# End-of-program ordering of the token-shift carry copies in the SP queue of a hand-synchronised macaron block (local-attention FFN, causal attention, FFN)

A Trainium2 kernel in raw Bass, reviewed for correctness before it was run.

## The reference

~~~python
import numpy as np
import jax
import jax.numpy as jnp
def _softmax(x, axis=-1):
    return jax.nn.softmax(x, axis=axis)
def _gelu(x):
    return jax.nn.gelu(x, approximate=True)
def _silu(x):
    return jax.nn.silu(x)
def _sigmoid(x):
    return jax.nn.sigmoid(x)
def _layernorm(x, axis=-1, eps=1e-05):
    m = jnp.mean(x, axis=axis, keepdims=True)
    v = jnp.var(x, axis=axis, keepdims=True)
    return (x - m) / jnp.sqrt(v + eps)
def _scatter_add(tgt, idx, src, axis=0):
    return tgt.at[idx].add(src)
def _segment_sum(src, seg, n):
    return jax.ops.segment_sum(src, seg, n)
kernel_name = 'mk_macaron_d1_jaxref_r8_261d13'
def setup_inputs(seed: int=0):
    np.random.seed(seed)
    _w = jnp.asarray
    def _L0_attn_setup():
        import jax, jax.numpy as jnp
        import numpy as np
        D_HEAD = 64
        MASK_FILL = -1000000.0
        key = jax.random.key(seed)
        ks = jax.random.split(key, 5)
        batch, seq, d_model, n_heads, d_head = (4, 256, 128, 16, D_HEAD)
        bound_qkv = float(np.sqrt(6.0 / (d_model + n_heads * d_head)))
        bound_out = float(np.sqrt(6.0 / (d_head + n_heads * d_model)))
        return {'resid': jax.random.normal(ks[0], (batch, seq, d_model), dtype=jnp.float32), 'W_Q': jax.random.uniform(ks[1], (d_model, n_heads, d_head), jnp.float32, -bound_qkv, bound_qkv), 'W_K': jax.random.uniform(ks[2], (d_model, n_heads, d_head), jnp.float32, -bound_qkv, bound_qkv), 'W_V': jax.random.uniform(ks[3], (d_model, n_heads, d_head), jnp.float32, -bound_qkv, bound_qkv), 'W_out': jax.random.uniform(ks[4], (d_head, n_heads, d_model), jnp.float32, -bound_out, bound_out), 'b_out': jnp.zeros((d_model,), dtype=jnp.float32)}
    _L0_attn_in = _L0_attn_setup()
    def _L0_ffn_setup():
        import jax, jax.numpy as jnp
        import numpy as np
        DIM = 128
        DEPTH = 2
        HEADS = 8
        DIM_HEAD = 64
        WINDOW = 64
        INNER = HEADS * DIM_HEAD
        HID = int(DIM * 4 * 2 / 3)
        B, N = (2, 1024)
        QK_SCALE = 8.0
        def shift_token(t):
            t1, t2 = jnp.split(t, 2, axis=-1)
            t2 = jnp.pad(t2, ((0, 0), (1, 0), (0, 0)))[:, :-1]
            return jnp.concatenate([t1, t2], axis=-1)
        def l2norm(t):
            return t / jnp.clip(jnp.linalg.norm(t, axis=-1, keepdims=True), 1e-12)
        def rotate_half(x):
            x1, x2 = jnp.split(x, 2, axis=-1)
            return jnp.concatenate([-x2, x1], axis=-1)
        def rotary_xpos(q, k):
            n = q.shape[-2]
            half_idx = jnp.arange(0, DIM_HEAD, 2, dtype=jnp.float32)
            inv_freq = 1.0 / 10000.0 ** (half_idx / DIM_HEAD)
            t = jnp.arange(n, dtype=jnp.float32)
            freqs = t[:, None] * inv_freq[None, :]
            freqs = jnp.concatenate([freqs, freqs], axis=-1)
            base = (half_idx + 0.4 * DIM_HEAD) / (1.4 * DIM_HEAD)
            power = (t - n // 2) / float(WINDOW // 2)
            scale = base[None, :] ** power[:, None]
            scale = jnp.concatenate([scale, scale], axis=-1)
            cos, sin = (jnp.cos(freqs), jnp.sin(freqs))
            q = q * cos * scale + rotate_half(q) * sin * scale
            k = k * cos / scale + rotate_half(k) * sin / scale
            return (q, k)
        def local_attention(q, k, v):
            b, h, n, d = q.shape
            w = n // WINDOW
            bq = q.reshape(b, h, w, WINDOW, d) * QK_SCALE
            bk = k.reshape(b, h, w, WINDOW, d)
            bv = v.reshape(b, h, w, WINDOW, d)
            def look_around(t):
                p = jnp.pad(t, ((0, 0), (0, 0), (1, 0), (0, 0), (0, 0)))
                return jnp.concatenate([p[:, :, :w], p[:, :, 1:]], axis=3)
            bk, bv = (look_around(bk), look_around(bv))
            bt = jnp.arange(n).reshape(w, WINDOW)
            btp = jnp.pad(bt, ((1, 0), (0, 0)), constant_values=-1)
            btk = jnp.concatenate([btp[:w], btp[1:]], axis=1)
            sim = jnp.einsum('bhwid,bhwjd->bhwij', bq, bk)
            i = bt[:, :, None]
            j = btk[:, None, :]
            mask = (i < j) | (i > j + WINDOW) | (j == -1)
            sim = jnp.where(mask, -jnp.finfo(sim.dtype).max, sim)
            attn = jax.nn.softmax(sim, axis=-1)
            out = jnp.einsum('bhwij,bhwjd->bhwid', attn, bv)
            return out.reshape(b, h, n, d)
        def _layer(x, wqkv, qs, ksc, wo, lg, lb, w1, b1, w2, b2):
            b, n, _ = x.shape
            h = shift_token(x)
            qkv = h @ wqkv
            q, k, v = jnp.split(qkv, 3, axis=-1)
            to_heads = lambda t: t.reshape(b, n, HEADS, DIM_HEAD).transpose(0, 2, 1, 3)
            q, k, v = (to_heads(q), to_heads(k), to_heads(v))
            q = l2norm(q) * qs
            k = l2norm(k) * ksc
            q, k = rotary_xpos(q, k)
            o = local_attention(q, k, v)
            o = o.transpose(0, 2, 1, 3).reshape(b, n, INNER)
            x = x + o @ wo
            h = shift_token(x)
            mu = h.mean(-1, keepdims=True)
            var = h.var(-1, keepdims=True)
            h = (h - mu) / jnp.sqrt(var + 1e-05) * lg + lb
            h = h @ w1 + b1
            a, g = jnp.split(h, 2, axis=-1)
            h = a * jax.nn.gelu(g, approximate=False)
            x = x + h @ w2 + b2
            return x
        key = jax.random.key(seed)
        ks = jax.random.split(key, 6)
        return {'x': jax.random.normal(ks[0], (B, N, DIM), jnp.float32), 'wqkv': jax.random.normal(ks[1], (DEPTH, DIM, 3 * INNER), jnp.float32) * 0.02, 'q_scale': jnp.ones((DEPTH, DIM_HEAD), jnp.float32), 'k_scale': jnp.ones((DEPTH, DIM_HEAD), jnp.float32), 'wo': jax.random.normal(ks[2], (DEPTH, INNER, DIM), jnp.float32) * 0.02, 'ln_g': jnp.ones((DEPTH, DIM), jnp.float32), 'ln_b': jnp.zeros((DEPTH, DIM), jnp.float32), 'w1': jax.random.normal(ks[3], (DEPTH, DIM, 2 * HID), jnp.float32) * 0.02, 'b1': jnp.zeros((DEPTH, 2 * HID), jnp.float32), 'w2': jax.random.normal(ks[4], (DEPTH, HID, DIM), jnp.float32) * 0.02, 'b2': jnp.zeros((DEPTH, DIM), jnp.float32)}
    _L0_ffn_in = _L0_ffn_setup()
    _d = {'L0_attn_resid': _L0_attn_in['resid'], 'L0_attn_W_Q': _L0_attn_in['W_Q'], 'L0_attn_W_K': _L0_attn_in['W_K'], 'L0_attn_W_V': _L0_attn_in['W_V'], 'L0_attn_W_out': _L0_attn_in['W_out'], 'L0_attn_b_out': _L0_attn_in['b_out'], 'L0_ffn_wqkv': _L0_ffn_in['wqkv'], 'L0_ffn_q_scale': _L0_ffn_in['q_scale'], 'L0_ffn_k_scale': _L0_ffn_in['k_scale'], 'L0_ffn_wo': _L0_ffn_in['wo'], 'L0_ffn_ln_g': _L0_ffn_in['ln_g'], 'L0_ffn_ln_b': _L0_ffn_in['ln_b'], 'L0_ffn_w1': _L0_ffn_in['w1'], 'L0_ffn_b1': _L0_ffn_in['b1'], 'L0_ffn_w2': _L0_ffn_in['w2'], 'L0_ffn_b2': _L0_ffn_in['b2']}
    _x0 = _d['L0_attn_resid']
    _d['L0_attn_resid'] = jax.random.normal(jax.random.fold_in(jax.random.key(seed), 1), (4, 1024, 128), dtype=_x0.dtype)
    del _x0
    return _d
def reference(L0_attn_resid, L0_attn_W_Q, L0_attn_W_K, L0_attn_W_V, L0_attn_W_out, L0_attn_b_out, L0_ffn_wqkv, L0_ffn_q_scale, L0_ffn_k_scale, L0_ffn_wo, L0_ffn_ln_g, L0_ffn_ln_b, L0_ffn_w1, L0_ffn_b1, L0_ffn_w2, L0_ffn_b2):
    def _L0_attn_ref(resid, W_Q, W_K, W_V, W_out, b_out):
        import jax, jax.numpy as jnp
        import numpy as np
        D_HEAD = 64
        MASK_FILL = -1000000.0
        seq = resid.shape[1]
        d_head = W_Q.shape[-1]
        q = jnp.einsum('bsd,dhk->bshk', resid, W_Q)
        k = jnp.einsum('bsd,dhk->bshk', resid, W_K)
        v = jnp.einsum('bsd,dhk->bshk', resid, W_V)
        scores = jnp.einsum('bqhk,bkhd->bhqd', q, k.astype(q.dtype)) if False else jnp.einsum('bqhc,bshc->bhqs', q, k)
        scores = scores / jnp.sqrt(jnp.asarray(d_head, dtype=scores.dtype))
        causal_mask = jnp.triu(jnp.ones((seq, seq), dtype=bool), k=1)
        scores = jnp.where(causal_mask, MASK_FILL, scores)
        probs = jax.nn.softmax(scores, axis=-1)
        z = jnp.einsum('bhqs,bshc->bqhc', probs, v)
        out = jnp.einsum('bqhc,chd->bqd', z, W_out) + b_out
        return out
    def _L0_ffn_ref(x, wqkv, q_scale, k_scale, wo, ln_g, ln_b, w1, b1, w2, b2):
        import jax, jax.numpy as jnp
        import numpy as np
        DIM = 128
        DEPTH = 2
        HEADS = 8
        DIM_HEAD = 64
        WINDOW = 64
        INNER = HEADS * DIM_HEAD
        HID = int(DIM * 4 * 2 / 3)
        B, N = (2, 1024)
        QK_SCALE = 8.0
        def shift_token(t):
            t1, t2 = jnp.split(t, 2, axis=-1)
            t2 = jnp.pad(t2, ((0, 0), (1, 0), (0, 0)))[:, :-1]
            return jnp.concatenate([t1, t2], axis=-1)
        def l2norm(t):
            return t / jnp.clip(jnp.linalg.norm(t, axis=-1, keepdims=True), 1e-12)
        def rotate_half(x):
            x1, x2 = jnp.split(x, 2, axis=-1)
            return jnp.concatenate([-x2, x1], axis=-1)
        def rotary_xpos(q, k):
            n = q.shape[-2]
            half_idx = jnp.arange(0, DIM_HEAD, 2, dtype=jnp.float32)
            inv_freq = 1.0 / 10000.0 ** (half_idx / DIM_HEAD)
            t = jnp.arange(n, dtype=jnp.float32)
            freqs = t[:, None] * inv_freq[None, :]
            freqs = jnp.concatenate([freqs, freqs], axis=-1)
            base = (half_idx + 0.4 * DIM_HEAD) / (1.4 * DIM_HEAD)
            power = (t - n // 2) / float(WINDOW // 2)
            scale = base[None, :] ** power[:, None]
            scale = jnp.concatenate([scale, scale], axis=-1)
            cos, sin = (jnp.cos(freqs), jnp.sin(freqs))
            q = q * cos * scale + rotate_half(q) * sin * scale
            k = k * cos / scale + rotate_half(k) * sin / scale
            return (q, k)
        def local_attention(q, k, v):
            b, h, n, d = q.shape
            w = n // WINDOW
            bq = q.reshape(b, h, w, WINDOW, d) * QK_SCALE
            bk = k.reshape(b, h, w, WINDOW, d)
            bv = v.reshape(b, h, w, WINDOW, d)
            def look_around(t):
                p = jnp.pad(t, ((0, 0), (0, 0), (1, 0), (0, 0), (0, 0)))
                return jnp.concatenate([p[:, :, :w], p[:, :, 1:]], axis=3)
            bk, bv = (look_around(bk), look_around(bv))
            bt = jnp.arange(n).reshape(w, WINDOW)
            btp = jnp.pad(bt, ((1, 0), (0, 0)), constant_values=-1)
            btk = jnp.concatenate([btp[:w], btp[1:]], axis=1)
            sim = jnp.einsum('bhwid,bhwjd->bhwij', bq, bk)
            i = bt[:, :, None]
            j = btk[:, None, :]
            mask = (i < j) | (i > j + WINDOW) | (j == -1)
            sim = jnp.where(mask, -jnp.finfo(sim.dtype).max, sim)
            attn = jax.nn.softmax(sim, axis=-1)
            out = jnp.einsum('bhwij,bhwjd->bhwid', attn, bv)
            return out.reshape(b, h, n, d)
        def _layer(x, wqkv, qs, ksc, wo, lg, lb, w1, b1, w2, b2):
            b, n, _ = x.shape
            h = shift_token(x)
            qkv = h @ wqkv
            q, k, v = jnp.split(qkv, 3, axis=-1)
            to_heads = lambda t: t.reshape(b, n, HEADS, DIM_HEAD).transpose(0, 2, 1, 3)
            q, k, v = (to_heads(q), to_heads(k), to_heads(v))
            q = l2norm(q) * qs
            k = l2norm(k) * ksc
            q, k = rotary_xpos(q, k)
            o = local_attention(q, k, v)
            o = o.transpose(0, 2, 1, 3).reshape(b, n, INNER)
            x = x + o @ wo
            h = shift_token(x)
            mu = h.mean(-1, keepdims=True)
            var = h.var(-1, keepdims=True)
            h = (h - mu) / jnp.sqrt(var + 1e-05) * lg + lb
            h = h @ w1 + b1
            a, g = jnp.split(h, 2, axis=-1)
            h = a * jax.nn.gelu(g, approximate=False)
            x = x + h @ w2 + b2
            return x
        for l in range(DEPTH):
            x = _layer(x, wqkv[l], q_scale[l], k_scale[l], wo[l], ln_g[l], ln_b[l], w1[l], b1[l], w2[l], b2[l])
        return x
    x = L0_attn_resid
    x = x + 0.5 * _L0_ffn_ref(_layernorm(x, axis=-1), L0_ffn_wqkv, L0_ffn_q_scale, L0_ffn_k_scale, L0_ffn_wo, L0_ffn_ln_g, L0_ffn_ln_b, L0_ffn_w1, L0_ffn_b1, L0_ffn_w2, L0_ffn_b2)
    x = x + _L0_attn_ref(_layernorm(x, axis=-1), L0_attn_W_Q, L0_attn_W_K, L0_attn_W_V, L0_attn_W_out, L0_attn_b_out)
    x = x + 0.5 * _L0_ffn_ref(_layernorm(x, axis=-1), L0_ffn_wqkv, L0_ffn_q_scale, L0_ffn_k_scale, L0_ffn_wo, L0_ffn_ln_g, L0_ffn_ln_b, L0_ffn_w1, L0_ffn_b1, L0_ffn_w2, L0_ffn_b2)
    return x
_drawn_inputs = setup_inputs
def setup_inputs(seed=0):
    import zlib
    import numpy as np
    out = dict(_drawn_inputs(seed))
    spreads = {'L0_attn_b_out': (0.0, 0.291),
     'L0_ffn_q_scale': (1.0, 0.6),
     'L0_ffn_k_scale': (1.0, 0.6),
     'L0_ffn_ln_g': (1.0, 0.6),
     'L0_ffn_ln_b': (0.0, 0.8),
     'L0_ffn_b1': (0.0, 0.8),
     'L0_ffn_b2': (0.0, 0.1)}
    factors = {'L0_attn_W_Q': 7.044,
     'L0_attn_W_K': 7.121,
     'L0_ffn_wqkv': 3.353,
     'L0_ffn_wo': 3.331,
     'L0_ffn_w1': 5.301,
     'L0_ffn_w2': 5.221}
    for name, (base, spread) in spreads.items():
        noise = np.random.default_rng([zlib.crc32(name.encode()), seed]).standard_normal(out[name].shape)
        drawn = base * np.exp(spread * noise) if base else spread * noise
        out[name] = jnp.asarray(drawn.astype(out[name].dtype))
    for name, factor in factors.items():
        out[name] = (out[name] * factor).astype(out[name].dtype)
    return out
~~~

## The kernel before

This version failed with a semaphore race:

~~~text
SemaphoreRace: The program ends on core 0 but no engine of the core is ordered after these semaphore increments. Wait for each on core 0 before the program ends (a plain Pool drain also waits for Pool's own DMAs):
  semaphore $150 carry_copied: SP (I-378) (incremented it to 512)
~~~

Parts that the change does not touch are left out, as marked.

~~~python
from contextlib import ExitStack
import concourse.bass as bass
from concourse import mybir
F32 = mybir.dt.float32
BF16 = mybir.dt.bfloat16
ACT = mybir.ActivationFunctionType
ALU = mybir.AluOpType
AX = mybir.AxisListType
P = 128
BANK = 512
GROUP = BANK // P
LN_EPS = 1e-5
NORM_FLOOR = 1e-24
MASKED = -1e30
def build_program(nc, x_in, wq_t, wk_t, wv, w_out, b_out, wqkv, qk_scale, wo, ln_g, ln_b,
                  w1, b1, w2, b2, rot_cos, rot_sin, local_mask, not_first, causal_mask, identity,
                  out):
    B, TOKENS, DIM = x_in.shape
    T = TOKENS // P
    DEPTH, _, INNER3 = wqkv.shape
    INNER = INNER3 // 3
    DH = qk_scale.shape[3]
    HEADS = INNER // DH
    PAIRS = HEADS // 2
    HID = w2.shape[1]
    HC = (HID + P - 1) // P
    HROWS = [min(P, HID - P * j) for j in range(HC)]
    NT = DEPTH * T
    W = P // 2
    AH = wq_t.shape[1]
    ADH = wq_t.shape[0]
    APAIRS = AH // 2
    CAUSAL_SCALE = float(ADH) ** -0.5
    assert DIM == P and DH == W and ADH == W and B * P == BANK and INNER == BANK
    with ExitStack() as ctx:
        def sb(name, shape, dt=F32, at=ctx):
            return at.enter_context(nc.sbuf_tensor(name, shape, dt))
        def sem(name):
            return ctx.enter_context(nc.semaphore(name))
# ... lines 40 to 50 left out
        scale_row = sb("scale_row", [P, DEPTH, 2, DH])
        cos_t = sb("cos_t", [P, NT, 2, DH])
        sin_t = sb("sin_t", [P, NT, 2, DH])
        lmask = sb("lmask", [P, NT, P], BF16)
        notfirst = sb("notfirst", [P, 2, NT])
        cmask = sb("cmask", [P, P], BF16)
        minus_half = sb("minus_half", [P, 2 * HEADS])
# ... lines 58 to 64 left out
        local = ExitStack()
        y = sb("y", [P, B, NT + T, P], at=local)
        a_in = sb("a_in", [P, B, P], at=local)
        h_t = sb("h_t", [P, B, P], at=local)
# ... lines 69 to 111 left out
        def bank(name, n=1):
            return ctx.enter_context(nc.psum_tensor(name, [P, n * BANK], F32))
# ... lines 114 to 125 left out
        names = """bias_in ln_stats ln_aggr ln_veps ln_rstd ln_out
            a_copied a_turned h_saved h_ready qk_made v_made squared summed clamped normed_r qk_normed
            rot_sin_done rot_cos_done rotated q_turned k_turned q_ready k_kept k_ready v_kept v_ready
            s_made max_ready exp_done rinv_ready p_ready p_turned pt_lo pt_hi z_made z_ready o_made
            y1_ready first_row h2_copied carry_copied c_stats c_agg c_eps c_rstd hn_ready t3_made
            hn_t_ready w1_copied gv_made gelu_done u_done w2_made bias_added y2_done
            m_made ca_stats ca_aggr ca_veps ca_rstd ca_xn ca_turned ca_xn_t m_copied
            ca_proj ca_q_ready ca_v_ready ca_s ca_max ca_exp ca_pt ca_pt_dve ca_pt_act ca_pv
            ca_rinv_ready ca_r_made ca_rt_ready ca_z_ready ca_o ca_x_added""".split()
        S = {n: sem(n) for n in names}
# ... lines 136 to 138 left out
        def live(i, lag):
            return not isinstance(i, int) or lag <= i < NT + lag
        def stack(eng, body):
            for i in range(4):
                body(i, True)
            with eng.Fori(4, NT - 1) as i:
                body(i, True)
            for i in range(NT - 1, NT + 3):
                body(i, False)
        def wide_banks(j):
            return ((ps_s[:, 0:BANK], ps_s[:, BANK:2 * BANK]), (ps_w, ps_z), (ps_v, ps_t))[j]
        def pe_stack(pe, p):
            def turn_tile(i):
                pe.wait_ge(S["a_copied"], 48 * (NT * p + i + 1))
                for b in range(B):
                    mm = pe.transpose(ps_v[:, P * b:P * b + P], a_in[:, b, :], ident[:])
                mm.then_inc(S["a_turned"], 1)
            def body(i, more):
                step = NT * p + i
                nA, nB, mC, mD = step * B, (step - 1) * B, step - 2, step - 3
                def project_qk(k):
# ... lines 160 to 237 left out
                def turn_hidden():
                    pe.wait_ge(S["hn_ready"], mC + 1)
                    pe.wait_ge(S["q_ready"], nA + B - 2 if live(i, 0) else NT * (p + 1) * B)
                    for b in range(B):
                        mm = pe.transpose(ps_t[:, P * b:P * b + P], hn[:, b, :], ident[:])
# ... lines 243 to 311 left out
        def act_stack(act, p):
            sc = nc.scalar
            def place_tile(i):
                act.wait_ge(S["a_turned"], NT * p + i + 1)
                src = ps_v[:, :].rearrange("p (b t) -> p b t", b=B)
                sc.copy(h_t[:, :, 1:P], src[:, :, 1:P])
                sc.activation(h_t[:, :, 0], src[:, :, 0], ACT.Copy, scale=notfirst[:, 0, bass.ds(i, 1)])\
                  .then_inc(S["h_ready"], 1)
            def body(i, more):
                step = NT * p + i
                nA, nB, mC = step * B, (step - 1) * B, step - 2
                def square(k):
# ... lines 324 to 411 left out
        def dve_stack(dve, p):
            v = nc.vector
            def body(i, more):
                step = NT * p + i
                nA, nB, mC, mD = step * B, (step - 1) * B, step - 2, step - 3
                def sum_squares(k):
# ... lines 418 to 457 left out
                def add_attention(k, ib):
                    b, tile = (k - 1) % B, i - 1 if k else i - 2
                    dve.wait_ge(S["o_made"], ib + 1)
                    if k == 1 and live(i, 2):
                        dve.wait_ge(S["bias_added"], mC + 1)
                        dve.wait_ge(S["h2_copied"], 32 * (mC + 1))
                        dve.wait_ge(S["carry_copied"], 16 * (mC + 1))
                    v.tensor_tensor(y1[:, b, :], y[:, b, tile, :], ps_w[:, 0:P],
                                    ALU.add).then_inc(S["y1_ready"], 1)
# ... lines 467 to 568 left out
        def pool_stack(pool, p):
            g = nc.gpsimd
            def body(i, more):
                step = NT * p + i
                nA, nB, mC = step * B, (step - 1) * B, step - 2
                def power(k):
# ... lines 575 to 587 left out
                def take_attention():
                    pool.wait_ge(S["y1_ready"], (mC + 1) * B)
                    wait(pool, S["carry_copied"], 16 * mC)
                    wait(pool, S["hn_ready"], mC)
                    g.tensor_tensor(h2[0:1, :, W:P], carry[:, :, :],
# ... lines 593 to 617 left out
        HALF = T // 2
        UNITS = 2 * T
# ... lines 620 to 624 left out
        EV = groups_before(T) // 2
# ... lines 626 to 780 left out
            def q_out(n, par, g):
                act.wait_ge(S["ca_proj"], 1 + 6 * n + g + 1)
                sc.activation(qm[:, par, g // 2, BANK * (g % 2):BANK * (g % 2) + BANK], ps_w[:, :],
                              ACT.Copy, scale=CAUSAL_SCALE).then_inc(S["ca_q_ready"], 1)
            def spread_out(n, half):
                act.wait_ge(S["ca_r_made"], 1 + 2 * n + half + 1)
                sc.copy(ca_rt[:, :], ps_w[:, :]).then_inc(S["ca_rt_ready"], 1)
            def start(b, n):
                act.wait_ge(S["ca_turned"], 1 + b + 1)
                sc.copy(xn_t[:, :], ps_qk[:, :]).then_inc(S["ca_xn_t"], 1)
                for g in range(4):
                    q_out(n, 0, g)
            def pair_body(b, pair, n, par, ahead, tail):
                for i in range(T):
                    for h in range(2):
                        act.wait_ge(S["ca_max"], UNITS * n + 2 * i + h + 1)
                        sc.activation(ca_p[:, i % 2, h, 0:(i + 1) * P], (ps_qk, ps_s)[h][:, 0:(i + 1) * P],
                                      ACT.Exp, bias=ca_nmax[:, par, i, h:h + 1],
                                      accum_out=ca_rsum[:, par, i, h:h + 1]).then_inc(S["ca_exp"], 1)
                        if i == 3 and h == 0 and ahead:
                            q_out(n + 1, 1 - par, 0)
                        if i == 4 and h == 0 and ahead:
                            q_out(n + 1, 1 - par, 1)
                        if i:
                            evacuate(n, i - 1, h)
                        elif tail:
                            evacuate(n - 1, T - 1, h)
                    if i == 1 and tail:
                        spread_out(n - 1, 1)
                    if i == 4 and ahead:
                        q_out(n + 1, 1 - par, 2)
                    if i == 5:
                        spread_out(n, 0)
                    if i == 6 and ahead:
                        q_out(n + 1, 1 - par, 3)
            def flush(b, n):
                for h in range(2):
                    evacuate(n - 1, T - 1, h)
                spread_out(n - 1, 1)
            causal(act, start, pair_body, flush)
        def dve_causal(dve):
            v = nc.vector
            dve.wait_ge(S["m_made"], AH - 3)
            for h, done in ((0, "ca_x_added"), (3, "ca_pt_dve"), (6, "ca_z_ready")):
                h1 = min(h + 3, 2 * GROUP)
                v.tensor_copy(m_sb[:, 2 * GROUP + h:2 * GROUP + h1, :], ps_s[:, P * h:P * h1])\
                 .then_inc(S[done], 1)
            def evacuate(n, i, h):
                for g in range(groups(i)):
                    k = groups_before(i, h, g)
                    if k % 2 == 0:
                        dve.wait_ge(S["ca_pt"], 2 * EV * n + k + 1)
                        k1 = min(i + 1, GROUP * g + GROUP)
                        v.tensor_copy(ca_pt[:, i % 2, h, GROUP * g:k1, :], ps_v[:, 0:P * (k1 - GROUP * g)])\
                         .then_inc(S["ca_pt_dve"], 1)
            def v_out(n, par, g):
                dve.wait_ge(S["ca_proj"], 1 + 6 * n + g + 1)
                v.tensor_copy(va[:, par, GROUP * (g - 4):GROUP * (g - 3), :], ps_w[:, :])\
                 .then_inc(S["ca_v_ready"], 1)
            def invert(n, par, half):
                dve.wait_ge(S["ca_exp"], 1 + UNITS * n + UNITS // 2 * (half + 1))
                wait(dve, S["ca_r_made"], 1 + 2 * n + half)
                sums = ca_rsum[:, par, HALF * half:HALF * half + HALF, :]
                v.reciprocal(ca_rinv[:, :, :, :], sums.unsqueeze(3).broadcast_to([P, HALF, 2, W]))\
                 .then_inc(S["ca_rinv_ready"], 1)
            def z_out(n, half):
                dve.wait_ge(S["ca_rt_ready"], 2 * n + half + 1)
                dve.wait_ge(S["ca_pv"], T * n + HALF * (half + 1))
                v.tensor_tensor(ca_z[:, :], ps_z[:, :], ca_rt[:, :], ALU.mult).then_inc(S["ca_z_ready"], 1)
            def x_add(b, n, half):
                dve.wait_ge(S["ca_o"], 2 * n + half + 1)
                dve.wait_ge(S["ca_x_added"], 1 + 2 * n + half)
                tiles = x[:, bass.ds(b, 1), HALF * half:HALF * half + HALF, :]
                v.tensor_tensor(tiles, tiles, ps_w[:, :], ALU.add).then_inc(S["ca_x_added"], 1)
            def start(b, n):
                for t in range(T):
                    st = v.bn_stats(stats[:, t, :], x[:, bass.ds(b, 1), t, :])
                st.then_inc(S["ca_stats"], 1)
                dve.wait_ge(S["ca_stats"], b + 1)
                v.memset(spare[:, :], 0.0)
                for t in range(T):
                    st = v.bn_aggr(mv[:, t, :], stats[:, t, :])
                st.then_inc(S["ca_aggr"], 1)
                dve.wait_ge(S["ca_rstd"], b + 1)
                dve.wait_ge(S["ca_turned"], 1 + b)
                for t in range(T):
                    st = v.tensor_scalar(xn[:, t, :], x[:, bass.ds(b, 1), t, :], mv[:, t, 0:1],
                                         rstd[:, t:t + 1], ALU.subtract, ALU.mult)
                st.then_inc(S["ca_xn"], 1)
                for g in (4, 5):
                    v_out(n, 0, g)
            def pair_body(b, pair, n, par, ahead, tail):
                for i in range(T):
                    for h in range(2):
                        dve.wait_ge(S["ca_s"], UNITS * n + 2 * i + h + 1)
                        v.tensor_reduce(ca_nmax[:, par, i, h:h + 1], (ps_qk, ps_s)[h][:, 0:(i + 1) * P],
                                        AX.X, ALU.max, negate=True).then_inc(S["ca_max"], 1)
                        if i:
                            evacuate(n, i - 1, h)
                        elif tail:
                            evacuate(n - 1, T - 1, h)
                        if i == 7 and h == 0 and ahead:
                            v_out(n + 1, 1 - par, 4)
                    if i == 0 and tail:
                        invert(n - 1, 1 - par, 1)
                    if i == 1 and tail:
                        z_out(n - 1, 1)
                    if i == 2 and tail:
                        x_add(b, n - 1, 1)
                    if i == 4:
                        invert(n, par, 0)
                    if i == 5:
                        z_out(n, 0)
                    if i == 6:
                        x_add(b, n, 0)
                    if i == 7 and ahead:
                        v_out(n + 1, 1 - par, 5)
            def flush(b, n):
                for h in range(2):
                    evacuate(n - 1, T - 1, h)
                invert(n - 1, 1, 1)
                z_out(n - 1, 1)
                x_add(b, n - 1, 1)
            causal(dve, start, pair_body, flush)
        def pool_causal(pool):
            g = nc.gpsimd
            def start(b, n):
                pool.wait_ge(S["ca_aggr"], b + 1)
                g.tensor_tensor(veps[:, :], mv[:, :, 1], eps_t[:, :], ALU.add).then_inc(S["ca_veps"], 1)
                pool.wait_ge(S["ca_veps"], b + 1)
                g.tensor_tensor(rstd[:, :], veps[:, :], minus_half[:, 0:T], ALU.pow).then_inc(S["ca_rstd"], 1)
            with pool.Fori(0, B) as b:
                start(b, APAIRS * b)
        def sp_stack(sp, p):
            def fetch_tile(i):
                step = NT * p + i
                wait(sp, S["a_turned"], step)
                before = i - 1 if not isinstance(i, int) or i else 0
                for dst, src in ((a_in[:, :, 0:W], y[:, :, i, 0:W]),
                                 (a_in[1:P, :, W:P], y[0:P - 1, :, i, W:P]),
                                 (a_in[0:1, :, W:P], y[P - 1:P, :, before, W:P])):
                    sp.dma_start(dst, src).then_inc(S["a_copied"], 16)
            def body(i, more):
                step = NT * p + i
                mC = step - 2
                if isinstance(i, int) and i == 0:
                    sp.wait_ge(S["ln_out"], T * (p + 1))
                    fetch_tile(0)
                if more:
                    fetch_tile(i + 1)
                if live(i, 2):
                    lay = (i - 2) // T
                    lay = lay if isinstance(lay, int) else sp.snap(lay)
                    wait(sp, S["gv_made"], mC * HC)
                    sp.dma_start(w1_cur[:, :], w1[bass.ds(lay, 1), :, :].rearrange("l k n -> k (l n)"))\
                      .then_inc(S["w1_copied"], 16)
                    sp.wait_ge(S["y1_ready"], (mC + 1) * B)
                    sp.wait_ge(S["first_row"], mC + 1)
                    sp.dma_start(h2[:, :, 0:W], y1[:, :, 0:W]).then_inc(S["h2_copied"], 16)
                    sp.dma_start(h2[1:P, :, W:P], y1[0:P - 1, :, W:P]).then_inc(S["h2_copied"], 16)
                    sp.dma_start(carry[:, :, :], y1[P - 1:P, :, W:P]).then_inc(S["carry_copied"], 16)
            stack(sp, body)
        def sp_causal(sp):
            def start(b, n):
                sp.wait_ge(S["ca_exp"], 1 + UNITS * n)
                sp.wait_ge(S["ca_z_ready"], 1 + 2 * n)
                sp.wait_ge(S["ca_proj"], 1 + 6 * n)
                sp.dma_start(m_cur[:, 0, :, :], m_sb[:, 0:2, :]).then_inc(S["m_copied"], 16)
            def pair_body(b, pair, n, par, ahead, tail):
                if ahead:
                    sp.wait_ge(S["ca_proj"], 1 + 6 * n + 1)
                    sp.dma_start(m_cur[:, 1 - par, :, :], m_sb[:, bass.ds(2 * pair + 2, 2), :])\
                      .then_inc(S["m_copied"], 16)
            causal(sp, start, pair_body, lambda b, n: None)
        block = ctx.enter_context(nc.Block())
        @block.sync
        def _(sp):
            sp.dma_start(x[:, :, :, :], x_in.rearrange("b (t p) d -> p b t d", p=P)).then_inc(x_loaded, 16)
            for dst, src in ((ident[:, :], identity), (wqkv_sb[:, :, :], wqkv.rearrange("l k n -> k l n")),
                             (wo_sb[:, :, :, :], wo.rearrange("l (j k) n -> k l j n", k=P)),
                             (g_col[:, :], ln_g), (b_col[:, :], ln_b), (b1_col[:, :, :, :], b1),
                             (b2_row[:, :, :], b2), (bout_row[:, :], b_out), (scale_row[:, :, :, :], qk_scale),
                             (notfirst[:, :, :], not_first), (probs[:, 0, 0:2, :], local_mask),
                             (probs[:, 1, 0, :], causal_mask)):
                sp.dma_start(dst, src).then_inc(const_loaded, 16)
            for j in range(HC):
                sp.dma_start(w2_sb[0:HROWS[j], :, j, :],
                             w2[:, P * j:P * j + HROWS[j], :].rearrange("l k n -> k l n")).then_inc(const_loaded, 16)
            for lay in range(DEPTH):
                for table, base in ((cos_t, rot_cos), (sin_t, rot_sin)):
                    sp.dma_start(table[:, lay * T:lay * T + T, :, :],
                                 base.rearrange("(t p) c d -> p t c d", p=P)).then_inc(const_loaded, 16)
            sp_stack(sp, 0)
            sp.wait_ge(stack_done, 1)
            for dst, src in ((wq_sb[:, :, :], wq_t), (wk_sb[:, :, :], wk_t), (wv_sb[:, :], wv),
                             (wout_sb[:, :, :], w_out)):
                sp.dma_start(dst, src).then_inc(heads_loaded, 16)
            sp_causal(sp)
            sp_stack(sp, 1)
            sp.wait_ge(stack_done, 2)
            sp.dma_start(out.rearrange("b (t p) d -> p b t d", p=P), x[:, :, :, :]).then_inc(stored, 16)
            sp.wait_ge(stored, 16)
        CONSTS = 16 * (12 + HC + 2 * DEPTH)
        @block.tensor
        def _(pe):
            pe.wait_ge(tables_ready, 1)
            pe_stack(pe, 0)
            pe_causal(pe)
            pe_stack(pe, 1)
        @block.scalar
        def _(act):
            act.wait_ge(tables_ready, 1)
            act.wait_ge(q_zeroed, 2)
            act_stack(act, 0)
            act_causal(act)
            act.wait_ge(q_zeroed, 4)
            act_stack(act, 1)
        @block.vector
        def _(dve):
            v = nc.vector
            dve.wait_ge(const_loaded, CONSTS)
            v.tensor_copy(ident_bf[:, :], ident[:, :])
            v.tensor_copy(cmask[:, :], probs[:, 1, 0, :])
            masks = lmask[:, :, :].rearrange("p (l t) k -> p l t k", l=DEPTH)
            for lay in range(DEPTH):
                v.tensor_copy(masks[:, lay, 0, :], probs[:, 0, 0, :])
                v.tensor_copy(masks[:, lay, 1:T, :],
                              probs[:, 0, 1, :].unsqueeze(1).broadcast_to([P, T - 1, P]))
                half = DH // 2
                tiles = slice(lay * T, lay * T + T)
                v.tensor_tensor(cos_t[:, tiles, :, :], cos_t[:, tiles, :, :],
                                scale_row[:, lay, :, :].unsqueeze(1).broadcast_to([P, T, 2, DH]), ALU.mult)
                for lo, hi in ((0, half), (half, 0)):
                    last = v.tensor_tensor(sin_t[:, tiles, :, lo:lo + half], sin_t[:, tiles, :, lo:lo + half],
                                           scale_row[:, lay, :, hi:hi + half].unsqueeze(1)
                                           .broadcast_to([P, T, 2, half]), ALU.mult)
            last.then_inc(tables_ready, 1)
            dve.wait_ge(tables_ready, 1)
            dve.wait_ge(x_loaded, 16)
            for p in range(2):
                dve_enter(dve, p)
                dve_stack(dve, p)
                dve.wait_ge(S["y2_done"], NT * (p + 1))
                v.scalar_tensor_tensor(x[:, :, :, :], y[:, :, NT:NT + T, :], 0.5, x[:, :, :, :],
                                       ALU.mult, ALU.add).then_inc(stack_done, 1)
                dve.wait_ge(stack_done, p + 1)
                if p == 0:
                    dve_causal(dve)
                    dve.wait_ge(S["ca_x_added"], 1 + 2 * APAIRS * B)
        @block.gpsimd
        def _(pool):
            g = nc.gpsimd
            g.memset(minus_half[:, :], -0.5)
            g.memset(eps_t[:, :], LN_EPS).then_inc(powers_ready, 1)
            pool.wait_ge(powers_ready, 1)
            pool.wait_ge(tables_ready, 1)
            for p in range(2):
                if p == 1:
                    pool.wait_ge(S["ca_x_added"], 1 + 2 * APAIRS * B)
                g.memset(q_t[0:W, :, 1:HEADS:2, :], 0.0).then_inc(q_zeroed, 1)
                pool.wait_ge(q_zeroed, 2 * p + 1)
                g.memset(q_t[W:P, :, 0:HEADS:2, :], 0.0).then_inc(q_zeroed, 1)
                pool.wait_ge(q_zeroed, 2 * p + 2)
                pool_enter(pool, p)
                pool_stack(pool, p)
                if p == 0:
                    pool.wait_ge(stack_done, 1)
                    pool_causal(pool)
def kernel(L0_attn_resid, L0_attn_W_Q, L0_attn_W_K, L0_attn_W_V, L0_attn_W_out, L0_attn_b_out,
           L0_ffn_wqkv, L0_ffn_q_scale, L0_ffn_k_scale, L0_ffn_wo, L0_ffn_ln_g, L0_ffn_ln_b,
           L0_ffn_w1, L0_ffn_b1, L0_ffn_w2, L0_ffn_b2):
    import numpy as np
    import concourse.bacc as bacc
    from concourse import mybir as mb
    from concourse.bass_utils import run_bass_kernel_spmd
    f = np.float32
    batches, tokens, dim = L0_attn_resid.shape
    depth, inner3 = L0_ffn_wqkv.shape[0], L0_ffn_wqkv.shape[2]
    dh = L0_ffn_q_scale.shape[1]
    hid = L0_ffn_w2.shape[1]
    heads, adh = L0_attn_W_Q.shape[1:]
    half_idx = np.arange(0, dh, 2, dtype=f)
    inv_freq = (f(1.0) / f(10000.0) ** (half_idx / f(dh))).astype(f)
    t = np.arange(tokens, dtype=f)
    freqs = t[:, None] * inv_freq[None, :]
    power = (t - f(tokens // 2)) / f(dh // 2)
    xpos = ((half_idx + f(0.4 * dh)) / f(1.4 * dh))[None, :].astype(f) ** power[:, None]
    cos, sin = np.cos(freqs), np.sin(freqs)
    pair = lambda a, b: np.concatenate([a, b], axis=1)
    rot_cos = np.stack([8 * pair(cos * xpos, cos * xpos), pair(cos / xpos, cos / xpos)], 1).astype(f)
    rot_sin = np.stack([8 * pair(-sin * xpos, sin * xpos), pair(-sin / xpos, sin / xpos)], 1).astype(f)
    w = dim // 2
    i, j = np.arange(w)[:, None], np.arange(w)[None, :]
    own, before = np.where(j <= i, 0.0, MASKED), np.where(j >= i, 0.0, MASKED)
    nothing = np.full((w, w), MASKED)
    second = np.concatenate([before, own], axis=1)
    masks = np.stack([np.concatenate([np.concatenate([own, nothing], 1), second], 0),
                      np.concatenate([np.concatenate([own, before], 1), second], 0)], 1).astype(f)
    i, j = np.arange(dim)[:, None], np.arange(dim)[None, :]
    not_first = np.ones((dim, 2, depth, tokens // dim), f)
    not_first[dim // 2:, 0, :, 0] = 0.0
    not_first[:, 1, :, 0] = 0.0
    rows = lambda a: np.broadcast_to(a, (dim, *a.shape))
    b1 = np.zeros((depth, 2, -(-hid // dim) * dim), f)
    b1[:, :, :hid] = np.asarray(L0_ffn_b1).reshape(depth, 2, hid)
    arrays = {
        "x_in": L0_attn_resid,
        "wq_t": np.transpose(L0_attn_W_Q, (2, 1, 0)),
        "wk_t": np.transpose(L0_attn_W_K, (2, 1, 0)),
        "wv": np.reshape(L0_attn_W_V, (dim, heads * adh)),
        "w_out": np.transpose(L0_attn_W_out, (1, 0, 2)).reshape(heads * adh // dim, dim, dim).transpose(1, 0, 2),
        "b_out": rows(np.asarray(L0_attn_b_out)),
        "wqkv": L0_ffn_wqkv,
        "qk_scale": rows(np.stack([L0_ffn_q_scale, L0_ffn_k_scale], 1)),
        "wo": L0_ffn_wo,
        "ln_g": np.transpose(L0_ffn_ln_g), "ln_b": np.transpose(L0_ffn_ln_b),
        "w1": L0_ffn_w1,
        "b1": b1.reshape(depth, 2, -1, dim).transpose(3, 0, 1, 2),
        "w2": L0_ffn_w2, "b2": rows(np.asarray(L0_ffn_b2)),
        "rot_cos": rot_cos, "rot_sin": rot_sin,
        "local_mask": masks, "not_first": not_first.reshape(dim, 2, -1),
        "causal_mask": np.where(j <= i, 0.0, MASKED).astype(f),
        "identity": np.eye(dim, dtype=f),
    }
    arrays = {k: np.ascontiguousarray(a) for k, a in arrays.items()}
    nc = bacc.Bacc("TRN2", target_bir_lowering=False, num_devices=1)
    args = [nc.dram_tensor(f"in_{k}", a.shape, mb.dt.from_np(a.dtype), kind="ExternalInput").ap()
            for k, a in arrays.items()]
    result = nc.dram_tensor("result", (batches, tokens, dim), mb.dt.float32, kind="ExternalOutput").ap()
    build_program(nc, *args, result)
    r = run_bass_kernel_spmd(nc, [{f"in_{k}": a for k, a in arrays.items()}], core_ids=[0])
    return r.results[0]["result"]
~~~

## The change

The kernel runs a two-layer local-attention stack, a 16-head causal attention and the same stack again, with five engines synchronised by hand. SP moves the token-shifted rows: each tile's last row goes into `carry` so that the next tile can use it as its row 0. The last such copy has no consumer, so SP now waits for the full count of `carry_copied` before it stores the result, and every DMA completion is then observed before the program ends.

~~~diff
--- before.py
+++ after.py
@@ -977,8 +977,9 @@
                 sp.dma_start(dst, src).then_inc(heads_loaded, 16)
             sp_causal(sp)
             sp_stack(sp, 1)
             sp.wait_ge(stack_done, 2)
+            sp.wait_ge(S["carry_copied"], 16 * 2 * NT)
             sp.dma_start(out.rearrange("b (t p) d -> p b t d", p=P), x[:, :, :, :]).then_inc(stored, 16)
             sp.wait_ge(stored, 16)
         CONSTS = 16 * (12 + HC + 2 * DEPTH)
         @block.tensor
~~~

## The check

The check is the build for the chip, then a run in the instruction-level simulator with its race detector on. The run must end, and the outputs must be finite and agree with the reference within bounds. The ways it can end:

A. it passes
B. a data race: two accesses to the same memory (SBUF, PSUM or DRAM) that nothing orders, a PSUM bank conflict among them
C. a semaphore race: a wait that different increments can meet, or an increment or clear that is not ordered with a wait and can change what the wait sees
D. deadlock or hang: instructions wait on each other for ever, whether the build finds the cycle, the simulator stops, or the run times out
E. NaN or inf turns up in an output or on the way
F. wrong values: finite, but they differ from the reference by more than the check allows
G. a read of memory that was never written or still holds another tile's data, or an access out of bounds
H. the build refuses the kernel: no space, an operand or instruction that the hardware rules do not allow, or a check of the builder such as low-precision accumulation
I. the chip stops the program with an error

## The review, before the run

**The new wait, by count.** `T` = 1024/128 = 8 and `NT` = `DEPTH * T` = 16, so `16 * 2 * NT` = 512. The only visible increment is the `carry` DMA under `if live(i, 2)` in `sp_stack`. `stack` runs i = 0..3 (live at 2 and 3: two trips), `Fori(4, NT - 1)` (i = 4..14: eleven) and i = 15..18 (live at 15, 16, 17: three). That is 16 trips per pass and 32 over both passes. At 16 each the total is 512, the value in the tool's report. The wait is reachable, and only the complete set of increments meets it.

**Deadlock.** The wait stands after `sp_stack(sp, 1)`, so SP has already issued all 32 copies. Their own prerequisites, `y1_ready` and `first_row`, do not depend on the new wait. No other engine waits for the final store. Safe.

**Other end-of-program increments.** The earlier report lists one semaphore only. `stored` is waited for at 16, and `stack_done` at 2. Nothing new is incremented. Safe.

**`carry`.** Pool reads it after `wait(pool, S["carry_copied"], 16 * mC)`. SP overwrites it only after `sp.wait_ge(S["first_row"], mC + 1)`, which appears to follow that read. In pass 1, the first Pool read has mC = 16 and waits for 256, which covers pass 0's last copy. The first tile multiplies `carry` by a zero of `notfirst`. That needs finite contents, which must come from an omitted initialisation.

**`h2`.** Row 0 is written by Pool after `hn_ready`, and the DMAs follow `first_row`, so the previous tile's reader has finished. Safe.

**`y1`, the place that deserves the least trust.** DVE overwrites it under `if k == 1 and live(i, 2)` with `16 * (mC + 1)` on `carry_copied`. Within a pass this covers the previous tile. Across passes it does not. Pass 1's first writes of `y1` (i = 1 with k = 1..3, then i = 2 with k = 0) come before the first such wait. Pass 0's last carry DMA, which reads `y1[P - 1:P]` and brings the semaphore to 256, has no visible direct wait before them.

Order could come from `dve_enter` or another omitted line. It could also come from later SP transfers: the Trainium skill (DMA: Bandwidth & Descriptors) says that a later descriptor's completion on one queue of an SDMA engine implies that earlier ones have finished reading. The transfers need not use the same engines, so this is not proof. The better evidence is the earlier run. Its complaint was raised at program end, well after those writes, and named only the increment to 512. A detector that reports data races as they occur would have stopped sooner. The doubt remains if data races are collected and judged later.

**Final store.** DVE updates `x` and increments `stack_done`. SP waits for 2, then stores. The additional wait only delays this. Safe.

**Build rules.** A second `wait_ge` before a DMA already occurs on SP (`y1_ready` then `first_row`). A threshold of 512 is below thresholds already used, such as `a_copied` at 48 × 32 = 1536. Safe.

**Values.** The wait changes no arithmetic. The shift indices are consistent: row 0 comes from row `P - 1` of the previous tile, and it is zeroed at tile 0 of both layers through `not_first`. `rot_cos` and `rot_sin` carry the factor 8 and the xpos scale, with the reciprocal for k. The masks use -1e30 and every row keeps its diagonal, so no softmax row is empty. Precision of the sharpened softmax and the exact GELU lie in omitted code. The earlier failure gives no evidence that the comparison was reached, so a value risk stays.

Chances: A 78%, B 8%, C 3%, D 1%, E 2%, F 6%, G 1%, H 1%, I 0%.

Forecast: A.

## The result

The version passed the check.

## Why

**What the change had to fix.** The earlier run named one unobserved increment: `semaphore $150 carry_copied: SP (I-378) (incremented it to 512)`. Counting shows why. The copy runs under `if live(i, 2)`: i = 2 and 3, eleven trips of `Fori(4, NT - 1)`, then i = 15, 16 and 17. That is 16 trips per pass and 32 over both passes, so 512.

In the last pass, Pool's wait at i = 17 has mC = 31 and asks for 16 × 31 = 496. DVE's wait before the last tile of `y1`, at i = 16, has mC = 30 and asks for 16 × 31 = 496. Both waits leave the last copy out, because no later tile uses it.

**Why the new wait holds.** `sp.wait_ge(S["carry_copied"], 16 * 2 * NT)` asks for 16 × 2 × 16 = 512. It follows `sp_stack(sp, 1)`, so SP has issued every copy that it waits for. None of the prerequisites of those copies, `y1_ready` and `first_row`, needs SP to go further. The pass confirms that the run ends and that the report is gone.

Slips close to it, not run:
- `16 * NT` is 256, already reached in the first pass, and would leave the increment to 512 unobserved.
- A threshold above 512 would never be met.
- The same wait before `sp_stack(sp, 1)` could see at most 256, and SP would stop there.

**Why the store's own wait was not enough.** The earlier version already ended with `sp.wait_ge(stored, 16)`, after a later DMA on the same SP queue. It still failed, so the detector does not count that later completion as observing the earlier increment. Here `carry_copied` itself must be waited for.

**One copy in flight.** Within a pass, DVE waits for the previous copy before it overwrites `y1`, and SP issues the next copy only after `sp.wait_ge(S["y1_ready"], (mC + 1) * B)`. Between passes, Pool's first wait is for 256, and SP's next copy needs `first_row`. Increments of two copies therefore should not mix within one threshold. The line that raises `first_row` is left out.

**`y1` between passes.** In the second pass DVE first waits for `carry_copied` at i = 2, k = 1. Its writes at i = 1 (k = 1 to 3) and at i = 2, k = 0 come earlier, while the last copy of the first pass reads `y1`. The passing run shows that the detector reports no race here. Which line orders the two is not settled, since `dve_enter` and others are left out.

A count supports the order on the queue. The copy's slowest dimension that is not 1 has size 4, so it should use four engines, the lowest-numbered. The later `a_in[:, :, 0:W]` load spans 128 partitions and should use all 16. Its completion therefore covers the copy's engines, and DVE's writes wait for `o_made`, which should follow that load through the projections. Whether the detector reasons this way is not shown.

**Values.** The wait changes no arithmetic, and the comparison passed.

## On a chip

The pass does not show behaviour on a chip. The Trainium skill (DMA: Bandwidth & Descriptors) says that only the full completion count means all data has landed, and the new wait asks for the full total, so this change itself leaves little open. The order of `y1` between the passes rests partly on omitted lines and on that page's rules for engines and queues.

## The review in hindsight

The forecast was right. The step that decided it was the count: 2 + 11 + 3 trips per pass, 32 in all, giving 512, matched with the value in the tool's report and with a wait placed after every issue.

One part stopped short. On `y1` the review said that the later transfers "need not use the same engines, so this is not proof". The printed slices, with B = 4 from the assert, allow that to be estimated: four engines for the carry copy against sixteen for the 128-partition `a_in` load. That would have narrowed the doubt, although it would not show what the detector credits.

The review also did not count the largest waits of the old version, 496 on both Pool and DVE, which explain why exactly one increment was left over. Its argument that the earlier run named only one increment was sound, and it was rightly kept short of certainty.

## What to carry to other kernels

When a copy feeds the next trip of a loop, the last trip's copy has no consumer, so compare the largest wait with the total of the increments: here 496 against 512. Put the closing wait after the last issue and take its threshold from the trips counted over every pass. A later DMA's completion on the same queue need not count for the detector as observing an earlier DMA's semaphore: here it did not.
